# A change to a kernel

A Trainium2 kernel in raw Bass. Each change is traced through the code before it is run; then its result is given, and at the end why.

## The inputs

The reference program's inputs, by name, type and shape:

~~~text
x: float32 [16, 256, 512]
ctx_1024: float32 [16, 256, 512]
L0_attn_norm_w: float32 [512]
L0_attn_Wq: float32 [512, 512]
L0_attn_Wk: float32 [512, 512]
L0_attn_Wv: float32 [512, 512]
L0_attn_Wbeta: float32 [8, 512]
L0_attn_bbeta: float32 [8]
L0_attn_Wig: float32 [8, 512]
L0_attn_big: float32 [8]
L0_attn_Wog: float32 [8, 512]
L0_attn_bog: float32 [8]
L0_attn_Wout: float32 [512, 512]
L0_attn_bout: float32 [512]
L0_ffn_gamma: float32 [512]
L0_ffn_beta: float32 [512]
L0_ffn_gate_w: float32 [8, 512]
L0_ffn_w1: float32 [8, 512, 2048]
L0_ffn_b1: float32 [8, 2048]
L0_ffn_w2: float32 [8, 2048, 512]
L0_ffn_b2: float32 [8, 512]
~~~

## The kernel

This version passes the check below. Parts that the changes do not touch are left out, as marked.

~~~python
import math
from contextlib import ExitStack
import numpy as np
import concourse.bass as bass
from concourse import mybir
F32 = mybir.dt.float32
F32R = mybir.dt.float32r
ALU = mybir.AluOpType
ACT = mybir.ActivationFunctionType
P = 128
B, L, D = 16, 256, 512
NH, DH = 8, 64
HALF = DH // 2
NT = L // P
KC = D // P
# ... lines 16 to 22 left out
NG = 3 * NH
SCANS = {3: (0, 1), 5: (2, 3, 4), 7: (5, 6, 7)}
LOW_ROW = 32
DW = P + L
# ... lines 27 to 29 left out
class Step:
    def __init__(self, n, i=None, stride=1):
        self.n, self.i, self.stride = n, i, stride
    def __add__(self, k):
        return Step(self.n + k, self.i, self.stride)
    def __sub__(self, k):
        return self + (-k)
    def within(self, count):
        return 0 <= self.n < count
    def after(self, per, done=0):
        at = self.n * per + done
        return at if self.i is None else self.i * (self.stride * per) + at
    def pair(self, per, done=0):
        at = self.n // 2 * per + done
        return at if self.i is None else self.i * per + at
    @property
    def index(self):
        return self.after(1)
    @property
    def odd(self):
        return self.n % 2
# ... lines 51 to 59 left out
def layer_program(nc, scope, x, xT, ctx_in, norm_w, wT, wgT, bg, woutT, bout, gamma, beta, w1, b1, w2, b2,
                  rope, decay, out):
    f_dram = nc.dram_tensor("f_dram", [2, NH * L], F32, kind="Internal").ap()
    rms_dram = nc.dram_tensor("rms_dram", [2, L], F32, kind="Internal").ap()
    x2_dram = nc.dram_tensor("x2_dram", [B * NT, P, D], F32, kind="Internal").ap()
# ... lines 65 to 76 left out
    def sem(name):
        return scope.enter_context(nc.semaphore(name))
    wqkv_hi = sb("wqkv_hi", [P, KC, 3 * D], F32R)
    wqkv_lo = sb("wqkv_lo", [P, KC, 3 * D], F32R)
    wg_parts = sb("wg_parts", [P, KC, LOW_ROW + NG], F32R)
    wg_hi, wg_lo = wg_parts[:, :, 0:NG], wg_parts[:, :, LOW_ROW:]
    wout_hi = sb("wout_hi", [P, KC, D], F32R)
    wout_lo = sb("wout_lo", [P, KC, D], F32R)
    bout_all = sb("bout_all", [P, 1, D])
# ... lines 86 to 90 left out
    x_both = sb("x_both", [P, 2 * NT, D])
    c_both = sb("c_both", [P, 2 * NT, D])
    xb_both = sb("xb_both", [P, 2 * NT, D])
# ... lines 94 to 96 left out
    xT_parts = [sb(f"xT_parts{p}", [P, 2, KC, L], F32R) for p in range(2)]
    xT_hi, xT_lo = [w[:, 0] for w in xT_parts], [w[:, 1] for w in xT_parts]
    xT_raw = sb("xT_raw", [P, KC, L])
    gates = sb("gates", [NG, L])
    gates_sum = sb("gates_sum", [NG, L])
    squares = sb("squares", [P, D])
    rms_rows = sb("rms_rows", [NG, L])
    f_all = sb("f_all", [P, NH, DW])
    decays = sb("decays", [P, NH, DW])
    rot = sb("rot", [P, 2 * NT, 2 * D])
    rot_a, rot_b = [rot[:, j, :] for j in range(NT)], [rot[:, NT + j, :] for j in range(NT)]
    v_sb = [sb(f"v{p}", [P, NT, D]) for p in range(2)]
    qkT = sb("qkT", [P, 2, KC, L])
    qT, kT = qkT[:, 0], qkT[:, 1]
    probs = sb("probs", [P, 4, DW])
    yT_hi = sb("yT_hi", [P, KC, L], F32R)
    yT_lo = sb("yT_lo", [P, KC, L], F32R)
    ctx_parts = sb("ctx_parts", [P, 2 * NT, D], F32R)
    ctx_hi, ctx_lo = ctx_parts[:, 0:NT, :], ctx_parts[:, NT:2 * NT, :]
    res = sb("res", [P, NT, D])
    wg_raw = sb("wg_raw", [P, KC, NG])
    normw = sb("normw", [P, KC])
    gate_bias = sb("gate_bias", [NG, 1])
# ... lines 120 to 128 left out
    rms = sb("rms", [P, 2, NT])
    g_tok = sb("g_tok", [P, NT, NH])
    o_tok = sb("o_tok", [P, 2, NT, NH])
# ... lines 132 to 135 left out
    w_raw = [rot[:, 0:NT, :].rearrange("p j n -> p (j n)").rearrange("p (k n) -> p k n", n=D),
             rot[:, NT:2 * NT, :].rearrange("p j n -> p (j n)").rearrange("p (k n) -> p k n", n=D),
             decays[:].rearrange("p h c -> p (h c)")[:, 0:KC * D].rearrange("p (k n) -> p k n", n=D)]
    wout_raw = over("wout_raw", [P, KC, D], F32, home["ctx_parts"])
    turn = [bank(f"turn{n}") for n in range(2)]
    qk_ps = bank("qk_ps", 1024)
    v_ps = bank("v_ps")
    s_ps = bank("s_ps")
    y_ps = bank("y_ps")
    gate_ps = bank("gate_ps")
    x_in = [sem(f"x_in{p}") for p in range(2)]
    ctx_loaded = [sem(f"ctx_loaded{p}") for p in range(2)]
    w_in, tables_in, const_in = [sem(f"w_in{n}") for n in range(4)], sem("tables_in"), sem("const_in")
    rope_in = sem("rope_in")
    ident_zero, ident_made, sums_made = sem("ident_zero"), sem("ident_made"), sem("sums_made")
    w_hi, w_lo = sem("w_hi"), sem("w_lo")
# ... lines 152 to 157 stand in the diff
    gates_turned, gates_tok = sem("gates_turned"), sem("gates_tok")
    f_stored, f_in, f_cleared, decay_done = sem("f_stored"), sem("f_in"), sem("f_cleared"), sem("decay_done")
    v_mm, qk_mm, v_done, rope_done = sem("v_mm"), sem("qk_mm"), sem("v_done"), sem("rope_done")
    rot_done, qo_done = sem("rot_done"), sem("qo_done")
    qk_turned, qkT_done = sem("qk_turned"), sem("qkT_done")
    s_mm, probs_done = sem("s_mm"), sem("probs_done")
# ... lines 164 to 172 left out
    W_GATES = KC
    W_OF = {2: W_GATES + KC, 0: W_GATES + 2 * KC, 1: W_GATES + 3 * KC}
# ... lines 175 to 177 left out
    def value_bank(b, c):
        return (y_ps, s_ps)[c % 2]
    def out_banks(b):
        return y_ps, s_ps
    def memory(b):
        return qk_ps[:, 0:D], qk_ps[:, D:2 * D]
# ... lines 184 to 208 left out
    xn = later("xn", home["xT_parts0"], D, NM, F32)
# ... lines 210 to 213 left out
    b2_all = probs[:, 0:2, :].rearrange("p n c -> p (n c)")[:, 0:D].unsqueeze(1)
    hid_hi, hid_lo = [[over(f"hid_{part}{n}", [P, T], F32R, home[at] + n * T * 4)[:] for n in range(2)]
                      for part, at in (("hi", "bout_all"), ("lo", "v0"))]
    w1_raw = [later("w1_raw0", home["xT_raw"], dt=F32), later("w1_raw1", home["rot"], dt=F32)]
# ... lines 218 to 227 left out
    acc = [y_ps, s_ps, qk_ps[:, 0:D], qk_ps[:, D:2 * D]]
    up_ps = [v_ps, gate_ps]
# ... lines 230 to 255 left out
    with nc.Block() as block:
        @block.sync
        def _(sp):
            def load_x(b):
                if b.n >= 2:
                    sp.wait_ge(xb_done, (b - 2).after(1, 1))
                sp.dma_start(x_sb[b.odd][:], x[b.index].rearrange("(j p) d -> p j d", p=P)).then_inc(x_in[b.odd], 16)
            def load_xT(b):
                if b.n >= 1:
                    sp.wait_ge(xT_lo_done, (b - 1).after(1, 1))
                sp.dma_start(xT_raw[:], xT[b.index].rearrange("(k p) t -> p k t", p=P)).then_inc(xT_in, 16)
# ... lines 267 to 270 left out
            sp.dma_start(wg_raw[:], wgT.rearrange("(k p) n -> p k n", p=P)).then_inc(const_in, 16)
            sp.dma_start(gate_bias[:], bg).then_inc(const_in, 16)
            def store_rms(b):
                sp.wait_ge(rms_done, b.after(1, 1))
                for j in range(NT):
# ... lines 276 to 282 stand in the diff
                sp.dma_start(f_dram[b.odd].rearrange("(h t) -> h t", h=NH), gates[0:NH, :]).then_inc(f_stored, 16)
                sp.wait_ge(f_stored, b.after(16, 16))
                if b.n == 1:
                    sp.wait_ge(decay_done, NH)
                rows = f_dram[b.odd].rearrange("(h t) -> h t", h=NH)
                sp.dma_start(f_all[:, :, P:DW], rows.partition_broadcast(P)).then_inc(f_in, 16)
                sp.dma_start(f_all[:, :, 0:P], rows[:, P:L].partition_broadcast(P)).then_inc(f_in, 16)
# ... lines 290 to 292 left out
            sp.dma_start(rope_sb[:], rope.rearrange("(j p) c -> p j c", p=P)).then_inc(rope_in, 16)
            load_w(1)
            sp.dma_start(memory_raw[:], decay).then_inc(tables_in, 16)
            load_xT(Step(1))
            load_x(Step(1))
# ... lines 298 to 311 stand in the diff
                    load_xT(b + 2)
                if b.within(B):
                    if b.n >= 2:
                        sp.wait_ge(u_done, (b - 2).after(NT, NT))
                    sp.dma_start(c_sb[b.odd][:], ctx_in[b.index].rearrange("(j p) d -> p j d", p=P)).then_inc(ctx_loaded[b.odd], 16)
# ... lines 317 to 368 left out
            sp.wait_ge(decay_done, last.after(NH, NH))
# ... lines 370 to 387 left out
        def _(act):
            def square_x(b):
                act.wait_ge(x_in[b.odd], b.pair(16, 16))
# ... lines 391 to 393 left out
                for j in range(NT):
                    if j >= 1:
                        act.wait_ge(sumsq_done, b.after(NT, j))
                    act.activation(squares[:], x_sb[b.odd][:, j, :], ACT.Square, scale=float(D) ** -0.5,
                                   accum_out=sumsq[:, j:j + 1]).then_inc(sumsq_done, 1)
            def x_high(b):
                act.wait_ge(xT_in, b.after(16, 16))
                if b.n >= 2:
                    act.wait_ge(qk_mm, (b - 2).after(NT, NT))
                act.activation(xT_hi[b.odd], xT_raw[:], ACT.Copy).then_inc(xT_hi_done, 1)
            def scale_rope(b):
                act.wait_ge(rms_done, b.after(1, 1))
                if b.n >= 1:
                    act.wait_ge(rope_done, (b - 1).after(NT, NT))
                else:
                    act.wait_ge(rope_in, 16)
                for j in range(NT):
                    act.activation(rope_x[:, j, :], rope_sb[:, j, :], ACT.Copy,
                                   scale=rms[:, b.odd, j:j + 1]).then_inc(rope_scaled, 1)
            act.wait_ge(ident_zero, 9)
            act.activation(warm[:], one[:], ACT.Sigmoid)
            x_high(Step(0))
# ... lines 416 to 424 stand in the diff
                    else:
                        act.activation(wout_hi[:, k, :], wout_raw[:, k, :], ACT.Copy).then_inc(w_hi, 1)
            def y_high(b, c):
                act.wait_ge(y_mm, b.after(KC, c + 1))
                if b.n >= 1 and c == 0:
                    act.wait_ge(out_mm, (b - 1).after(NT, NT))
                act.activation(yT_hi[:, c, :], value_bank(b, c)[:, 0:L], ACT.Copy).then_inc(y_hi_done, 1)
            def gate_low(b):
# ... lines 433 to 435 left out
                act.activation(gates_sum[:], gate_ps[LOW_ROW:LOW_ROW + NG, 0:L], ACT.Copy).then_inc(gates_low_out, 1)
            def gate(b):
                act.wait_ge(gates_summed, b.after(1, 1))
                if b.n >= 1:
                    act.wait_ge(f_stored, (b - 1).after(16, 16))
                    if b.n >= 2:
                        act.wait_ge(decay_done, (b - 1).after(NH, NH))
                    act.wait_ge(gates_turned, (b - 1).after(1, 1))
                act.activation(gates[:], gates_sum[:], ACT.Sigmoid, bias=gate_bias[:]).then_inc(gates_done, 1)
            def keep_qkT(b, j):
                if b.n >= 1 and j == 0:
                    act.wait_ge(s_mm, (b - 1).after(NH, NH))
                for n, dst in enumerate((qT, kT)):
                    act.wait_ge(qk_turned, b.after(2 * NT, 2 * j + n + 1))
                    act.activation(dst[:, :, j * P:(j + 1) * P], turn[n][:].rearrange("p (k t) -> p k t", k=KC),
                                   ACT.Copy).then_inc(qkT_done, 1)
            def square_ctx(b):
                act.wait_ge(ctx_loaded[b.odd], b.pair(16, 16))
                if b.n == 0:
                    act.wait_ge(tables_in, 16 * 2)
                for j in range(NT):
                    c = c_sb[b.odd][:, j, :]
                    act.activation(c, c, ACT.Square, scale=shrink[:, j:j + 1]).then_inc(ctx_squared, 1)
                act.wait_ge(ctx_squared, b.after(NT, NT))
                if b.n == 0:
                    act.wait_ge(w_lo, W_OUT)
                act.activation(ctx_hi, c_sb[b.odd][:], ACT.Copy).then_inc(ctx_hi_done, 1)
            def grow_memory(b):
                for j in range(NT):
# ... lines 465 to 467 left out
                    act.activation(c_sb[b.odd][:, j, :], memory(b)[j], ACT.Identity, bias=one[:],
                                   scale=grow[:, j:j + 1]).then_inc(mem_grown, 1)
            def scale_x2(b):
                act.wait_ge(shift_done, b.after(1, 1))
                for j in range(NT):
                    act.activation(res[:, j, :], res[:, j, :], ACT.Identity, bias=shift[:, j:j + 1],
                                   scale=rstd[:, j:j + 1]).then_inc(x2_done, 1)
            def body(b):
# ... lines 476 to 492 stand in the diff
                        expert_normalize(Step(0), 0)
                    if b.n == B and c in (1, 3):
                        gelu(Step(0), c // 2)
                if b.n == -1:
# ... lines 497 to 523 stand in the diff
                e, s = slab(e, s)
                act.wait_ge(w1_in[s % 2], e.after(16 * SC // 2, 16 * (s // 2 + 1)))
                if e.i is None and e.n == 0 and s < 2:
                    act.wait_ge(qk_mm, NT * B)
                else:
                    act.wait_ge(up_mm, e.after(FC, CS * (s - 1)))
                act.activation(w1_hi[s % 2][:], w1_raw[s % 2][:], ACT.Copy).then_inc(w1_hi_done, 1)
            def split_w2(e, s):
                e, s = slab(e, s)
                act.wait_ge(w2_in[s % 2], e.after(16 * SC // 2, 16 * (s // 2 + 1)))
                if e.i is None and e.n == 0 and s < 2:
                    if s == 1:
                        act.wait_ge(out_mm, NT * B)
                else:
                    act.wait_ge(down_mm, e.after(FC, CS * (s - 1)))
                act.activation(w2_hi[s % 2][:], w2_raw[s % 2][:], ACT.Copy).then_inc(w2_hi_done, 1)
            def token_high(e, k):
# ... lines 541 to 544 left out
                act.activation(xnT_hi[e.odd][:, k, :], turn[k % 2][:], ACT.Copy).then_inc(xnT_hi_done, 1)
            def expert_normalize(e, n):
                src, dst = ((x2, xn), (e_res, e_res))[n]
# ... lines 548 to 550 left out
                elif n == 0:
                    act.wait_ge(qk_mm, NT * (B - 1))
                for m in range(NM):
                    act.activation(dst[:, m, :], src[:, m, :], ACT.Identity, bias=e_shift[n][:, m:m + 1],
# ... lines 555 to 559 left out
            def expert(e, more):
                for c in range(FC):
# ... lines 562 to 567 left out
                    if c % CS == 1 and (more or c // CS + 1 < SC):
                        split_w2(e, c // CS + 1)
# ... lines 570 to 578 left out
        def _(pool):
# ... lines 580 to 588 left out
            pool.memset(wg_parts[:, :, NG:LOW_ROW].bitcast(F32), 0.0).then_inc(wg_zero, 1)
# ... lines 590 to 592 left out
            pool.affine_select(out=diag[:, 0:P], in_=diag[:, 0:P], compare_op=ALU.not_equal, fill=1.0, base=0,
                               pattern=[[-1, P]], channel_multiplier=1).then_inc(ident_made, 1)
            pool.affine_select(out=diag[:, P:DW], in_=diag[:, P:DW], compare_op=ALU.not_equal, fill=1.0, base=0,
                               pattern=[[-1, L]], channel_multiplier=1).then_inc(ident_made, 1)
            def rms_scale(b):
                pool.wait_ge(sumsq_done, b.after(NT, NT))
# ... lines 599 to 612 stand in the diff
                if b.n >= 1:
                    pool.wait_ge(x2_done, (b - 1).after(NT, NT))
                pool.tensor_tensor(shift[:], mean_var[0][:, :, 1], ln_eps[:], ALU.add).then_inc(eps_scaled, 1)
                pool.wait_ge(eps_scaled, b.after(2, 1))
                pool.tensor_tensor(shift[:], shift[:], ln_eps[:], ALU.mult).then_inc(eps_scaled, 1)
                pool.wait_ge(eps_scaled, b.after(2, 2))
# ... lines 619 to 624 left out
                pool.tensor_tensor(shift[:], shift[:], rstd[:], ALU.mult).then_inc(shift_done, 1)
            def context_low(b):
                pool.wait_ge(ctx_hi_done, b.after(1, 1))
                if b.n >= 1:
                    pool.wait_ge(mem_mm, (b - 1).after(NT, NT))
                pool.tensor_tensor(ctx_lo, c_sb[b.odd][:], ctx_hi.bitcast(F32), ALU.subtract).then_inc(ctx_lo_done, 1)
            def rotate(b, j):
                pool.wait_ge(rope_done, b.after(NT, j + 1))
                a = rot_a[j]
                pool.tensor_tensor(a, a, rot_b[j], ALU.add).then_inc(rot_done, 1)
                pool.wait_ge(rot_done, b.after(NT, j + 1))
                q = rot_a[j][:, 0:D].rearrange("p (h d) -> p h d", h=NH)
                o = o_tok[:, b.odd, j, :].unsqueeze(2).broadcast_to([P, NH, DH])
                pool.tensor_tensor(q, q, o, ALU.mult).then_inc(qo_done, 1)
            def residual(b):
                pool.wait_ge(x_in[b.odd], b.pair(16, 16))
                if b.n == 0:
                    pool.wait_ge(tables_in, 16 * 2)
                if b.n >= 2:
# ... lines 644 to 654 stand in the diff
                if (b - 1).within(B):
# ... lines 656 to 662 stand in the diff
                if b.n == 0:
                    residual(b)
                if b.within(B):
                    rotate(b, 1)
                if (b + 1).within(B) and b.n >= 1:
                    residual(b + 1)
                if b.n == B - 1:
                    first_w1_low()
                    split_w2(Step(0), 0)
# ... lines 672 to 680 left out
            def add_b2(e):
# ... lines 682 to 688 left out
                pool.tensor_tensor(x2b[:], x2[:], b2_all[:].broadcast_to([P, NM, D]), ALU.add).then_inc(x2b_half, 1)
                pool.wait_ge(x2b_half, e.after(1, 1))
                pool.tensor_tensor(x2b[:], x2b[:], x2[:], ALU.add).then_inc(x2b_done, 1)
            def first_w1_low():
                pool.wait_ge(w1_hi_done, 1)
                pool.tensor_tensor(w1_lo[0], w1_raw[0], w1_hi[0].bitcast(F32), ALU.subtract).then_inc(w1_lo_done, 1)
            def split_w2(e, s):
                e, s = slab(e, s)
                pool.wait_ge(w2_hi_done, e.after(SC, s + 1))
                pool.tensor_tensor(w2_lo[s % 2][:], w2_raw[s % 2][:], w2_hi[s % 2][:].bitcast(F32), ALU.subtract)\
                    .then_inc(w2_lo_done, 1)
            def split_w1(e, s):
# ... lines 701 to 704 left out
                pool.tensor_tensor(w1_lo[s % 2][:], w1_raw[s % 2][:], w1_hi[s % 2][:].bitcast(F32), ALU.subtract)\
                    .then_inc(w1_lo_done, 1)
            def expert(e, more):
                if e.n >= 1:
                    expert_scale(e - 1, 1)
                for s in range(SC):
                    if more or s + 1 < SC:
                        split_w1(e, s + 1)
                        split_w2(e, s + 1)
# ... lines 714 to 727 left out
        def _(dve):
            dve.wait_ge(const_in, 16 * CONSTS)
            for k in range(KC):
                dve.wait_ge(w_hi, k + 1)
                dve.scalar_tensor_tensor(out=wg_lo[:, k, :], in0=wg_raw[:, k, :], scalar=normw[:, k:k + 1],
                                         in1=wg_hi[:, k, :].bitcast(F32), op0=ALU.mult, op1=ALU.subtract).then_inc(w_lo, 1)
            def weights_low(n, ks=range(KC)):
                for k in ks:
                    dve.wait_ge(w_hi, KC + (1, 2, 0, 3)[n] * KC + k + 1)
                    if n < 3:
                        cols = slice(n * D, (n + 1) * D)
                        dve.scalar_tensor_tensor(out=wqkv_lo[:, k, cols], in0=w_raw[n][:, k, :], scalar=normw[:, k:k + 1],
                                                 in1=wqkv_hi[:, k, cols].bitcast(F32), op0=ALU.mult,
                                                 op1=ALU.subtract).then_inc(w_lo, 1)
                    else:
                        dve.tensor_tensor(wout_lo[:, k, :], wout_raw[:, k, :], wout_hi[:, k, :].bitcast(F32),
                                          ALU.subtract).then_inc(w_lo, 1)
            def sum_gates(b):
# ... lines 746 to 755 stand in the diff
                if b.n >= 1:
                    dve.wait_ge(v_done, (b - 1).after(NT, NT))
                if b.n >= 2:
                    dve.wait_ge(qo_done, (b - 2).after(NT, NT))
                tok = gate_ps[:, L:L + NT * NG].rearrange("p (j g) -> p j g", g=NG)
                for j in range(NT):
                    dve.tensor_scalar(g_tok[:, j, :], tok[:, j, NH:2 * NH], rms[:, b.odd, j:j + 1], float(DH) ** -0.5,
                                      ALU.mult, ALU.mult).then_inc(gates_tok, 1)
                dve.tensor_copy(o_tok[:, b.odd], tok[:, :, 2 * NH:NG]).then_inc(gates_tok, 1)
            def clear_f(b):
                dve.wait_ge(f_in, b.after(32, 32))
                if b.n == 0:
                    dve.wait_ge(ident_made, 3)
                dve.memset(f_all[:, :, P:P + 1], 0.0).then_inc(f_cleared, 1)
            def scan(b, n):
                dve.wait_ge(f_cleared, b.after(1, 1))
                if b.n >= 1:
                    dve.wait_ge(probs_done, (b - 1).after(NH, n + 1))
                dve.tensor_tensor_scan(decays[:, n, :], f_all[:, n, :], diag[:], 0.0, ALU.mult, ALU.add).then_inc(decay_done, 1)
            def gate_v(b, j):
                dve.wait_ge(v_mm, b.after(NT, j + 1))
# ... lines 777 to 784 stand in the diff
                dve.wait_ge(rope_scaled, b.after(NT, j + 1))
                if b.n >= 1:
                    dve.wait_ge(qk_turned, (b - 1).after(2 * NT, 2 * NT))
                src = qk_ps[:].rearrange("p (h d) -> p h d", d=DH)
                a = rot_a[j].rearrange("p (h d) -> p h d", d=DH)
                s = rot_b[j].rearrange("p (h d) -> p h d", d=DH)
                def table(lo, hi):
                    return rope_x[:, j:j + 1, lo:hi].broadcast_to([P, 2 * NH, hi - lo])
                dve.tensor_tensor(a, src, table(0, DH), ALU.mult)
                dve.tensor_tensor(s[:, :, 0:HALF], src[:, :, HALF:DH], table(DH, DH + HALF), ALU.mult)
                dve.tensor_tensor(s[:, :, HALF:DH], src[:, :, 0:HALF], table(DH + HALF, 2 * DH), ALU.mult).then_inc(rope_done, 1)
            def weigh(b, n):
                dve.wait_ge(s_mm, b.after(NH, n + 1))
                dve.wait_ge(decay_done, b.after(NH, n + 1))
                if n >= 4:
                    dve.wait_ge(y_mm, b.after(KC, (n - 4) // 2 + 1))
                elif b.n >= 1:
                    dve.wait_ge(y_mm, (b - 1).after(KC, (n + 4) // 2 + 1))
                dve.tensor_tensor(probs[:, n % 4, :], score_banks(b)[n % 2][:, 0:DW], decays[:, n, :], ALU.mult).then_inc(probs_done, 1)
            def y_low(b, c):
                dve.wait_ge(y_hi_done, b.after(KC, c + 1))
                dve.tensor_tensor(yT_lo[:, c, :], value_bank(b, c)[:, 0:L], yT_hi[:, c, :].bitcast(F32),
                                  ALU.subtract).then_inc(y_lo_done, 1)
            def add_residual(b, j):
# ... lines 809 to 812 left out
                dve.tensor_tensor(res[:, j, :], out_banks(b)[j][:], xb[b.odd][:, j, :], ALU.add).then_inc(res_done, 1)
            def norm_stats(b, n):
# ... lines 815 to 817 left out
                elif n == 1 and b.n >= 1:
# ... lines 819 to 827 left out
            def add_memory(b):
                dve.wait_ge(mean_done[0], b.after(NT, NT))
                for j in range(NT):
                    dve.wait_ge(mem_grown, b.after(NT, j + 1))
                    dve.scalar_tensor_tensor(out=res[:, j, :], in0=res[:, j, :], scalar=mean_var[0][:, j, 0:1],
                                             in1=c_sb[b.odd][:, j, :], op0=ALU.subtract, op1=ALU.mult).then_inc(u_done, 1)
            def body(b):
                if b.n == B + 1:
                    add_memory(b - 2)
                    norm_stats(b - 2, 1)
                for n in range(NH):
                    if (b - 2).within(B) and b.n <= B and n == (b.n == B):
                        add_memory(b - 2)
                        norm_stats(b - 2, 1)
# ... lines 842 to 847 stand in the diff
                    if (b - 1).within(B) and b.n != B and n in (3, 5, 7):
                        y_low(b - 1, (n - 3) // 2)
                    if b.n == B and n in (3, 5, 7):
                        y_low(b - 1, (n - 3) // 2)
                    if b.n == B and n == 7:
                        split_hidden(Step(0), 0)
                    if b.n == B - 1 and n == 1:
                        token_stats(range(0, NM - 1))
                    if b.n == B - 1 and n == 2:
                        token_stats(range(NM - 1, NM))
                    if b.n == B - 1 and n == 4:
# ... lines 859 to 875 stand in the diff
                    y_low(b - 1, KC - 1)
                if b.within(B) and b.n != 0:
                    rope_parts(b, 1)
# ... lines 879 to 884 stand in the diff
                    split_hidden(Step(0), 1)
                if (b - 1).within(B):
                    for j in range(NT):
                        add_residual(b - 1, j)
                        if b.n == B - 1:
                            token_low(Step(0), 2 * j)
# ... lines 891 to 901 stand in the diff
                dve.wait_ge(x2_in, 16)
                for m in ms:
                    dve.bn_stats(e_stats[0][:, m, :], x2[:, m, :]).then_inc(e_stats_done[0], 1)
            def token_means():
                dve.wait_ge(e_stats_done[0], NM)
# ... lines 907 to 909 left out
            def expert_stats(e, n):
                src = (x2, e_res)[n]
                if n == 0:
                    dve.wait_ge(x2_in, e.after(16, 16))
                for m in range(NM):
                    if n == 1:
                        dve.wait_ge(e_res_done, e.after(NM, m + 1))
                    dve.bn_stats(e_stats[n][:, m, :], src[:, m, :]).then_inc(e_stats_done[n], 1)
# ... lines 918 to 921 left out
            def token_low(e, k):
                dve.wait_ge(xnT_hi_done, e.after(KC, k + 1))
                dve.tensor_tensor(xnT_lo[e.odd][:, k, :], turn[k % 2][:], xnT_hi[e.odd][:, k, :].bitcast(F32), ALU.subtract)\
                    .then_inc(xnT_lo_done, 1)
            def split_hidden(e, c):
# ... lines 927 to 929 left out
                elif not late(e, c):
# ... lines 931 to 935 left out
                dve.tensor_tensor(low, up_ps[c % 2][:], high.bitcast(F32), ALU.subtract).then_inc(hid_lo_done, 1)
# ... lines 937 to 948 left out
            def finish_norm(e, m):
                dve.wait_ge(e_rstd_done[1], e.after(1, m + 1))
                dve.tensor_scalar(e_res[:, m, :], e_res[:, m, :], e_mean_var[1][:, m, 0:1], e_rstd[1][:, m:m + 1],
                                  ALU.subtract, ALU.mult).then_inc(out_done, 1)
# ... lines 953 to 977 left out
        def _(pe):
            pe.wait_ge(ident_made, 1)
            for _ in range(WARM_UP):
                pe.matmul(gate_ps[:, 0:P], ident[:], ident[:], start=True, stop=True)
            def gate_products(b):
                if b.n == 0:
                    pe.wait_ge(w_lo, W_GATES)
# ... lines 985 to 1003 stand in the diff
                pe.wait_ge(gates_done, b.after(1, 1))
                for j in range(NT):
                    mm = pe.matmul(gate_ps[:, L + j * NG:L + (j + 1) * NG], gates[:, j * P:(j + 1) * P],
# ... lines 1007 to 1020 stand in the diff
                elif k == 0 and n == 0 and j == 0 and b.n >= 2:
# ... lines 1022 to 1029 stand in the diff
                                   k == 0, k == KC - 1)
                if k == KC - 1 and n == 2:
                    mm.then_inc(v_mm, 1)
                if k == KC - 1 and n == 1:
                    mm.then_inc(qk_mm, 1)
            def turn_qk(b, j):
                    pe.wait_ge(qo_done, b.after(NT, j + 1))
                    for n in range(2):
                        if j == 1 and b.n == B - 1 and b.i is None:
                            pe.wait_ge(xnT_lo_done, KC - 1 + n)
                        elif j == 1:
                            pe.wait_ge(qkT_done, b.after(2 * NT, n + 1))
                        elif b.n >= 1:
                            pe.wait_ge(probs_done, (b - 1).after(NH, NH))
                        else:
                            pe.wait_ge(ident_made, 3)
                        for k in range(KC):
                            mm = pe.transpose(turn[n][:, k * P:(k + 1) * P],
                                              rot_a[j][:, n * D + k * P:n * D + (k + 1) * P], ident[:])
                        mm.then_inc(qk_turned, 1)
            def scores(b, c):
                if c == 0:
                    pe.wait_ge(qkT_done, b.after(2 * NT, 2 * NT))
                if c >= 1:
                    pe.wait_ge(probs_done, b.after(NH, 2 * c))
                halves = (slice(0, DH), slice(DH, 2 * DH))
                for rows, bank in zip(halves, score_banks(b)):
                    pe.matmul(bank[:, 0:P], kT[rows, c, P:L], qT[rows, c, P:L], start=True, stop=True)
                for rows, bank in zip(halves, score_banks(b)):
                    pe.matmul(bank[:, P:DW], kT[rows, c, 0:P], qT[rows, c, 0:L], start=True, stop=True).then_inc(s_mm, 1)
            def weighted_values(b, c):
                if c >= 2:
                    pe.wait_ge(y_lo_done, b.after(KC, c - 1))
                elif c == 0 and b.n >= 1:
                    pe.wait_ge(res_done, (b - 1).after(NT, NT))
                y = value_bank(b, c)
                v = v_sb[b.odd]
                pe.wait_ge(probs_done, b.after(NH, 2 * c + 2))
                for n in (2 * c, 2 * c + 1):
                    rows = slice(n % 2 * DH, (n % 2 + 1) * DH)
                    pe.matmul(y[rows, 0:L], v[:, 0, n * DH:(n + 1) * DH], probs[:, n % 4, P:DW],
                              start=True, stop=False)
                for n in (2 * c, 2 * c + 1):
                    rows = slice(n % 2 * DH, (n % 2 + 1) * DH)
                    mm = pe.matmul(y[rows, P:L], v[:, 1, n * DH:(n + 1) * DH], probs[:, n % 4, 0:P],
                                   start=False, stop=True)
                mm.then_inc(y_mm, 1)
            def slot(b, n):
# ... lines 1078 to 1083 left out
                elif (b - 1).within(B) and (n % 2 == 0 and not (late_turn and n == 0) or late_turn and n == 1):
                    scores(b - 1, n // 2)
                if b.n == B and n % 2 == 1:
                    for k in (n // 2 * 2, n // 2 * 2 + 1):
                        up(Step(0), k // KC, k % KC)
                if (b - 1).within(B) and n in (2, 4, 6):
# ... lines 1090 to 1096 stand in the diff
                if b.n == 1 and n == 1:
                    scores(b - 1, 0)
                if (b - 1).within(B) and n == NH - 1:
                    weighted_values(b - 1, n // 2)
            def project_out(b):
                if b.n == 0:
                    pe.wait_ge(w_lo, W_OUT)
                for j in range(NT):
# ... lines 1105 to 1109 left out
                    for k in range(KC):
# ... lines 1111 to 1113 left out
                        mm = exact_product(pe, out_banks(b)[j][:], yT_hi[:, k, tok], yT_lo[:, k, tok],
                                           wout_hi[:, k, :], wout_lo[:, k, :], k == 0, k == KC - 1)
                    mm.then_inc(out_mm, 1)
# ... lines 1117 to 1131 left out
            def body(b):
                for n in range(NH):
# ... lines 1134 to 1149 left out
            def turn_tokens(e, k):
# ... lines 1151 to 1156 left out
                for m in range(NM):
                    mm = pe.transpose(turn[k % 2][:, m * P:(m + 1) * P], xn[:, m, k * P:(k + 1) * P], ident[:])
                mm.then_inc(xn_turned, 1)
            def up(e, c, k):
                s = c // CS
                if k == 0:
# ... lines 1163 to 1166 left out
                    elif c == 0:
                        pe.wait_ge(v_done, NT * B)
                    else:
                        pe.wait_ge(gates_tok, (NT + 1) * B)
# ... lines 1171 to 1173 left out
                mm = exact_product(pe, up_ps[c % 2][:], w1_hi[s % 2][:, k, cols], w1_lo[s % 2][:, k, cols],
                                   xnT_hi[e.odd][:, k, :], xnT_lo[e.odd][:, k, :], k == 0, k == KC - 1)
                if k == KC - 1:
                    mm.then_inc(up_mm, 1)
# ... lines 1178 to 1182 left out
            def down(e, c):
# ... lines 1184 to 1186 left out
                for m in range(NM):
                    if c == 0 and e.n >= 1:
                        pe.wait_ge(e_res_done, e.after(NM, m + 1 - NM))
                    elif c == 0 and m < NT:
                        pe.wait_ge(res_done, NT * (B - 1) + m + 1)
                    elif c == 0:
                        pe.wait_ge(mem_grown, NT * (B - 1) + m - NT + 1)
                    mm = down_share(e, c, m)
                mm.then_inc(down_mm, 1)
            def down_tiles(e):
                pe.wait_ge(w2_lo_done, e.after(SC, SC))
                for m in range(NM):
                    for c in range(FC - CS, FC):
                        if m == 0:
                            pe.wait_ge(hid_lo_done, e.after(FC, c + 1))
                        mm = down_share(e, c, m)
                    mm.then_inc(tile_mm, 1)
# ... lines 1204 to 1220 left out
def rope_tables():
    half = np.arange(HALF, dtype=np.float32) / np.float32(HALF)
    inv_freq = np.float32(1.0) / np.float32(THETA) ** half
    angles = np.arange(L, dtype=np.float32)[:, None] * inv_freq[None, :]
# ... lines 1225 to 1232 left out
def kernel(**inputs):
# ... lines 1234 to 1243 left out
    arrays = {
# ... lines 1245 to 1247 left out
        "bg": np.concatenate([arr(a + n) for n in ("bbeta", "big", "bog")]).reshape(NG, 1), "woutT": turned(a + "Wout"), "bout": arr(a + "bout"),
# ... lines 1249 to 1254 left out
    out = nc.dram_tensor("out_0", (B, L, D), F32, kind="ExternalOutput").ap()
# ... lines 1256 to 1258 left out
~~~

## The check

Each version is built for the chip and then run in the instruction-level simulator with its race detector on. The run must end, and the outputs must be finite and agree with the reference within bounds. A version can fail by a data race, a semaphore race, a deadlock, NaN or inf, wrong values, a read of memory that it has not written, or a refusal by the build. The simulator fills memory that was never written with NaN and refuses most reads of bytes that still belong to an earlier tile.

## Change 1, to the kernel above

~~~diff
--- before.py
+++ after.py
@@ -152,6 +152,7 @@
     sumsq_done, rms_pre, rms_done = sem("sumsq_done"), sem("rms_pre"), sem("rms_done")
     rms_stored, rms_in, rope_scaled = sem("rms_stored"), sem("rms_in"), sem("rope_scaled")
     xb_done, xT_in = sem("xb_done"), sem("xT_in")
+    first_lo_done = sem("first_lo_done")
     xT_hi_done, xT_lo_done = sem("xT_hi_done"), sem("xT_lo_done")
     gates_ps, gates_done = sem("gates_ps"), sem("gates_done")
     gates_low_out, gates_added, gates_summed, wg_zero = sem("gates_low_out"), sem("gates_added"), sem("gates_summed"), sem("wg_zero")
@@ -276,7 +277,7 @@
                     sp.dma_start(rms_dram[b.odd, j * P:(j + 1) * P].rearrange("(p a) -> p a", a=1), rms[:, b.odd, j:j + 1])\
                         .then_inc(rms_stored, 16)
             def spread_rms(b):
-                sp.wait_ge(rms_stored, (b - 1).after(32, 32))
+                sp.wait_ge(rms_stored, (b - 2).after(32, 32))
                 sp.dma_start(rms_rows[:], rms_dram[b.odd].partition_broadcast(NG)).then_inc(rms_in, 16)
             def spread_f(b):
                 sp.wait_ge(gates_done, b.after(1, 1))
@@ -298,14 +299,12 @@
             sp.dma_start(bout_all[:, 0, :], bout.partition_broadcast(P)).then_inc(tables_in, 16)
             sp.dma_start(wout_raw[:], woutT.rearrange("(k p) n -> p k n", p=P)).then_inc(w_in[3], 16)
             spread_f(Step(0))
-            store_rms(Step(1))
             sp.dma_start(gamma_sb[:], gamma).then_inc(e_const_in, 16)
             sp.dma_start(beta_sb[:], beta).then_inc(e_const_in, 16)
             sp.dma_start(b1_cols[:], b1).then_inc(e_const_in, 16)
             def body(b):
-                if (b + 1).within(B):
-                    if b.n >= 1:
-                        store_rms(b + 1)
+                if (b + 1).within(B) and b.n >= 1:
+                    store_rms(b + 1)
                     spread_rms(b + 1)
                 if (b + 2).within(B):
                     load_x(b + 2)
@@ -416,9 +415,9 @@
             act.wait_ge(const_in, 16 * CONSTS)
             for k in range(KC):
                 act.activation(wg_hi[:, k, :], wg_raw[:, k, :], ACT.Copy, scale=normw[:, k:k + 1]).then_inc(w_hi, 1)
-            def weights_high(n, ks=range(KC)):
+            def weights_high(n):
                 act.wait_ge(w_in[n], 16)
-                for k in ks:
+                for k in range(KC):
                     if n < 3:
                         act.activation(wqkv_hi[:, k, n * D:(n + 1) * D], w_raw[n][:, k, :], ACT.Copy,
                                        scale=normw[:, k:k + 1]).then_inc(w_hi, 1)
@@ -476,17 +475,20 @@
                 if (b - 1).within(B) and b.n <= B - 1:
                     keep_qkT(b - 1, 1)
                 if (b + 1).within(B) and b.n >= 0:
-                    x_high(b + 1)
+                    if b.n >= 1:
+                        x_high(b + 1)
                     square_x(b + 1)
                 if b.n == 0:
                     weights_high(3)
-                if 1 <= b.n <= B - 1:
+                if 2 <= b.n <= B - 1:
                     square_ctx(b - 1)
                 for c in range(KC):
                     if (b - 1).within(B):
                         y_high(b - 1, c)
                     if 1 <= b.n <= B - 1 and c == 0:
                         scale_rope(b)
+                    if b.n == 1 and c == 0:
+                        square_ctx(b - 1)
                     if (b - 2).within(B) and b.n <= B and c == 0:
                         scale_x2(b - 2)
                     if b.n == B - 1 and c == 2:
@@ -497,27 +499,26 @@
                     weights_high(2)
                     square_x(b + 1)
                     weights_high(0)
+                    weights_high(1)
+                    scale_rope(b + 1)
                 if b.within(B):
                     keep_qkT(b, 0)
                 if (b + 1).within(B):
                     gate_low(b + 1)
                 if b.n == -1:
-                    weights_high(1, range(0, 2))
+                    x_high(b + 2)
                 if (b + 1).within(B):
                     gate(b + 1)
-                if b.n == -1:
-                    weights_high(1, range(2, KC))
-                    scale_rope(b + 1)
                 if b.n == B - 1:
                     split_w1(Step(0), 0)
                     act.wait_ge(e_const_in, 16 * 3)
                     for k in range(KC):
                         token_high(Step(0), k)
                     keep_qkT(b, 1)
-                    split_w2(Step(0), 0)
                 if (b - 1).within(B):
                     grow_memory(b - 1)
                 if b.n == B - 1:
+                    split_w2(Step(0), 0)
                     square_ctx(b)
                     act.activation(warm[:], one[:], ACT.Gelu)
             def split_w1(e, s):
@@ -599,14 +600,17 @@
                 if b.n >= 2:
                     pool.wait_ge(rope_scaled, (b - 2).after(NT, NT))
                     pool.wait_ge(gates_tok, (b - 2).after(NT + 1, NT + 1))
-                if b.n >= 3:
-                    pool.wait_ge(rms_stored, (b - 3).after(32, 32))
                 scale = rms[:, b.odd, :]
                 pool.tensor_tensor(scale, sumsq[:], rms_eps[:], ALU.add).then_inc(rms_pre, 1)
                 pool.wait_ge(rms_pre, b.after(1, 1))
                 pool.tensor_tensor(scale, scale, minus_half[:], ALU.pow).then_inc(rms_done, 1)
             def x_low(b):
                 pool.wait_ge(xT_hi_done, b.after(1, 1))
+                if b.n == 0:
+                    for k in range(KC):
+                        pool.tensor_tensor(xT_lo[0][:, k, :], xT_raw[:, k, :], xT_hi[0][:, k, :].bitcast(F32), ALU.subtract)\
+                            .then_inc((first_lo_done, xT_lo_done)[k == KC - 1], 1)
+                    return
                 pool.tensor_tensor(xT_lo[b.odd], xT_raw[:], xT_hi[b.odd].bitcast(F32), ALU.subtract).then_inc(xT_lo_done, 1)
             def norm_scale(b):
                 pool.wait_ge(mean_done[1], b.after(NT, NT))
@@ -644,11 +648,14 @@
                     pool.wait_ge(res_done, (b - 2).after(NT, NT))
                 pool.tensor_tensor(xb[b.odd][:], x_sb[b.odd][:], bout_all[:].broadcast_to([P, NT, D]), ALU.add).then_inc(xb_done, 1)
             def body(b):
+                if b.n == -1:
+                    x_low(b + 1)
+                if b.n == 0:
+                    x_low(b + 1)
+                    rotate(b, 0)
                 if (b + 1).within(B):
-                    if b.n == -1:
-                        x_low(b + 1)
                     rms_scale(b + 1)
-                    if b.n >= 0:
+                    if b.n >= 1:
                         x_low(b + 1)
                 if (b - 2).within(B):
                     norm_scale(b - 2)
@@ -656,7 +663,7 @@
                     context_low(b - 1)
                 if b.n == 1:
                     residual(b)
-                if b.within(B):
+                if b.within(B) and b.n >= 1:
                     rotate(b, 0)
                 if b.n == B - 1:
                     expert_scale(Step(0), 0)
@@ -746,10 +753,10 @@
                 dve.wait_ge(gates_low_out, b.after(1, 1))
                 dve.tensor_tensor(gates_sum[:], gate_ps[0:NG, 0:L], gates_sum[:], ALU.add).then_inc(gates_added, 1)
                 dve.wait_ge(gates_added, b.after(1, 1))
-                if b.n == 0:
+                if b.n <= 1:
                     dve.tensor_tensor(gates_sum[:], gate_ps[0:NG, L:2 * L], gates_sum[:], ALU.mult).then_inc(gates_summed, 1)
                 else:
-                    dve.wait_ge(rms_in, (b - 1).after(16, 16))
+                    dve.wait_ge(rms_in, (b - 2).after(16, 16))
                     dve.tensor_tensor(gates_sum[:], gates_sum[:], rms_rows[:], ALU.mult).then_inc(gates_summed, 1)
             def token_gates(b):
                 dve.wait_ge(gates_turned, b.after(1, 1))
@@ -777,8 +784,9 @@
                 dve.wait_ge(gates_tok, b.after(NT + 1, NT + 1))
                 if b.n >= 2 and j == 0:
                     dve.wait_ge(y_mm, (b - 2).after(KC, KC))
+                src = y_ps if b.n == 0 and j == 1 else v_ps
                 dve.tensor_tensor(v_sb[b.odd][:, j, :].rearrange("p (h d) -> p h d", h=NH),
-                                  v_ps[:].rearrange("p (h d) -> p h d", h=NH),
+                                  src[:].rearrange("p (h d) -> p h d", h=NH),
                                   g_tok[:, j, :].unsqueeze(2).broadcast_to([P, NH, DH]), ALU.mult).then_inc(v_done, 1)
             def rope_parts(b, j):
                 dve.wait_ge(qk_mm, b.after(NT, j + 1))
@@ -842,6 +850,15 @@
                     if (b - 1).within(B) and n % 2 == 0:
                         weigh(b - 1, n)
                         weigh(b - 1, n + 1)
+                    if b.n == 1 and n == 0:
+                        scan(b - 1, 4)
+                        scan(b - 1, 5)
+                    if b.n == 1 and n == 2:
+                        scan(b - 1, 6)
+                        scan(b - 1, 7)
+                        weights_low(3)
+                    if b.n == 0 and n == 2:
+                        rope_parts(b, 0)
                     if b.within(B) and n == 2:
                         token_gates(b)
                         gate_v(b, 0)
@@ -859,17 +876,16 @@
                         token_means()
                     if b.n == 0 and n == 0:
                         dve.wait_ge(w_lo, W_OF[1])
-                    if b.within(B) and n == 3:
+                    if b.n == 0 and n == 3:
+                        gate_v(b, 1)
+                        rope_parts(b, 1)
+                        clear_f(b)
+                    if b.within(B) and n == 3 and b.n != 0:
                         rope_parts(b, 0)
-                        if b.n == 0:
-                            gate_v(b, 1)
                         clear_f(b)
-                    if b.within(B):
+                    if b.within(B) and b.n != 0:
                         for m in SCANS.get(n, ()):
-                            if b.n != 0 or m < 2:
-                                scan(b, m)
-                    if b.n == 0 and n == 3:
-                        rope_parts(b, 1)
+                            scan(b, m)
                     if b.within(B) and n == 6 and b.n != 0:
                         gate_v(b, 1)
                 if (b - 1).within(B):
@@ -879,6 +895,7 @@
                 if b.n == -1:
                     weights_low(2)
                     weights_low(0)
+                    weights_low(1)
                 if (b + 1).within(B):
                     sum_gates(b + 1)
                 if b.n == B:
@@ -891,11 +908,10 @@
                             token_low(Step(0), 2 * j + 1)
                     norm_stats(b - 1, 0)
                 if b.n == 0:
-                    for m in range(2, NH):
+                    dve.wait_ge(qo_done, b.after(NT, NT))
+                    for m in range(0, 4):
                         scan(b, m)
-                    weights_low(3)
                 if b.n == -1:
-                    weights_low(1)
                     dve.wait_ge(tables_in, 16 * 2)
                     dve.tensor_copy(sums[:].rearrange("p a t -> p (a t)"), memory_raw[:, 0:2 * P]).then_inc(sums_made, 1)
             def token_stats(ms):
@@ -985,19 +1001,26 @@
                     pe.wait_ge(wg_zero, 1)
                 else:
                     pe.wait_ge(gates_tok, (b - 1).after(NT + 1, NT + 1))
-                pe.wait_ge(xT_lo_done, b.after(1, 1))
+                if b.n >= 1:
+                    pe.wait_ge(xT_lo_done, b.after(1, 1))
                 pe.matmul(gate_ps[0:LOW_ROW + NG, 0:L], wg_parts[:, 0, :], xT_hi[b.odd][:, 0, :], start=True, stop=False)
                 for k in range(KC):
+                    if b.n == 0 and k < KC - 1:
+                        pe.wait_ge(first_lo_done, k + 1)
+                    elif b.n == 0:
+                        pe.wait_ge(xT_lo_done, 1)
                     pe.matmul(gate_ps[0:NG, 0:L], wg_hi[:, k, :], xT_lo[b.odd][:, k, :], start=False, stop=False)
                 for k in range(1, KC):
                     mm = pe.matmul(gate_ps[0:LOW_ROW + NG, 0:L], wg_parts[:, k, :], xT_hi[b.odd][:, k, :],
                                    start=False, stop=k == KC - 1)
-                if b.n >= 1:
+                if b.n == 1:
+                    rms_on_rows(b)
+                elif b.n >= 2:
                     mm.then_inc(gates_ps, 1)
-            def first_rms():
-                pe.wait_ge(rms_done, 1)
+            def rms_on_rows(b):
+                pe.wait_ge(rms_done, b.after(1, 1))
                 for j in range(NT):
-                    mm = pe.matmul(gate_ps[0:NG, L + j * P:L + (j + 1) * P], rms[:, 0, j:j + 1].broadcast_to([P, NG]),
+                    mm = pe.matmul(gate_ps[0:NG, L + j * P:L + (j + 1) * P], rms[:, b.odd, j:j + 1].broadcast_to([P, NG]),
                                    ident[:], start=True, stop=True)
                 mm.then_inc(gates_ps, 1)
             def turn_gates(b):
@@ -1007,14 +1030,17 @@
                                    ident[0:NG, 0:NG], start=True, stop=True)
                 mm.then_inc(gates_turned, 1)
             def project_share(b, g):
-                if b.n == 0 and g == KC:
-                    first_rms()
+                if b.n == 0 and g == 2 * KC:
+                    rms_on_rows(b)
+                if b.n == 0 and g == 4 * KC:
+                    turn_gates(b)
                 j, n, k = g // (3 * KC), (2, 0, 1)[g // KC % 3], g % KC
-                dst = v_ps[:] if n == 2 else qk_ps[:, n * D:(n + 1) * D]
+                spare = b.n == 0 and j == 1
+                dst = (y_ps if spare else v_ps)[:] if n == 2 else qk_ps[:, n * D:(n + 1) * D]
                 if k == 0 and n == 2 and j == 0:
                     if b.n >= 1:
                         pe.wait_ge(v_done, (b - 1).after(NT, NT))
-                elif k == 0 and n == 2:
+                elif k == 0 and n == 2 and not spare:
                     pe.wait_ge(v_done, b.after(NT, 1))
                 elif k == 0 and n == 0 and j == 0 and b.n == 1:
                     pe.wait_ge(rope_done, (b - 1).after(NT, NT))
@@ -1022,8 +1048,8 @@
                     pe.wait_ge(mem_grown, (b - 2).after(NT, NT))
                 elif k == 0 and n == 0 and j == 1:
                     pe.wait_ge(rope_done, b.after(NT, 1))
-                if b.n == 0 and k == 0 and j == 0:
-                    pe.wait_ge(w_lo, W_OF[n])
+                if b.n == 0 and j == 0:
+                    pe.wait_ge(w_lo, W_OF[n] - KC + k + 1)
                 tok = slice(j * P, (j + 1) * P)
                 mm = exact_product(pe, dst, xT_hi[b.odd][:, k, tok], xT_lo[b.odd][:, k, tok],
                                    wqkv_hi[:, k, n * D:(n + 1) * D], wqkv_lo[:, k, n * D:(n + 1) * D],
@@ -1090,7 +1116,7 @@
                     weighted_values(b - 1, n // 2 - 1)
                 if b.within(B):
                     project_share(b, 3 * n + 2)
-                    if n == 2:
+                    if n == 2 and b.n >= 1:
                         turn_gates(b)
                 if (b - 1).within(B) and late_turn and b.n >= 2 and n == 0:
                     turn_qk(b - 1, 1)
~~~

### Trace

1. The hunks, in order.
   - A new semaphore `first_lo_done` is declared.
   - `spread_rms` waits `rms_stored` at `(b - 2)` instead of `(b - 1)`.
   - On sync, `store_rms(Step(1))` goes, and store and spread now run only for batches 2 and up (`rms_dram`, `rms_rows`).
   - On scalar, `weights_high(1)` moves forward, `x_high(1)` moves into body(-1), `square_ctx(0)` moves behind `scale_rope(1)`, and the late `split_w2` moves after `grow_memory`.
   - On gpsimd, the `rms_stored` wait in `rms_scale` goes, `x_low(0)` is cut into four, and `x_low(1)` and `rotate(0, 0)` move to the top of body(0).
   - On vector, `sum_gates` uses the PSUM rms for batches 0 and 1, `gate_v(0, 1)` reads `y_ps`, the scans of batch 0 are spread out, `rope_parts(0, 0)` moves before `token_gates(0)`, and `weights_low(1)` and `weights_low(3)` move.
   - On tensor, `gate_products(0)` waits per chunk, `first_rms` becomes `rms_on_rows` for batches 0 and 1, `turn_gates(0)` moves to g = 16, and the second v share of batch 0 goes to `y_ps`.

2. rms counts. The first store is now batch 2, made in body(1), and raises `rms_stored` to 32. `spread_rms(2)` waits `(0).after(32, 32)` = 32, and `sum_gates(2)` waits `rms_in` 16. A middle trip, batch 7, waits 32·6 = 192 after stores 2..7, which is six stores. The last, batch 15, waits 32·14 = 448, after fourteen stores. The counts agree.

3. Can `rms_scale(4)` overwrite `rms[:, 0]` while the store of batch 2 still reads it, now that its wait is gone? It still has `pool.wait_ge(gates_tok, (b - 2).after(NT + 1, NT + 1))`, meaning `token_gates(2)` finished. That follows `gates_turned`, `gates_done` and `gates_summed` of batch 2, and `gates_summed` follows `rms_in` 16, which the spread raises only after `rms_stored` 32. For batch 3 there is no store of batch 1 left to overwrite. This closes through the gate chain.

4. Weights. `w_lo` reaches 4 for the gates, then 8 (n = 2), 12 (n = 0) and 16 (n = 1). PE waits `W_OF[n] - KC + k + 1`: 5..8, 9..12, 13..16. Scalar produces `w_hi` in the order 2, 0, 1, which matches the `(1, 2, 0, 3)` offsets. `weights_low(3)` now runs in vector body(1) at n = 2. `square_ctx(0)` waits `w_lo, W_OUT` after `y_high(0, 0)`, which needs only `weigh(0, 0)` and `weigh(0, 1)`, both issued at n = 0 before it. No cycle appears there.

5. First low parts. The first three of four ops raise `first_lo_done`, the fourth raises `xT_lo_done` to 1. PE waits 1, 2, 3 and then `xT_lo_done` 1, so it sees all four. `load_xT(1)` waits `xT_lo_done` 1 alone before overwriting `xT_raw`. The four ops cover the same partitions, so each core executes its share in order; the Trainium skill's GPSIMD page warns about a later instruction that reads partitions a different core wrote, which is not this case. `x_high(1)` waits `xT_in` 32 and writes `xT_parts1`; `x_low(1)` waits `xT_hi_done` 2.

6. `rms_on_rows(1)` writes `gate_ps[0:NG, L:2L]`. That region last held the turned gates of batch 0, and `gate_products(1)` waits `gates_tok` 3 before anything is written. `sum_gates` has one PSUM input beside `gates_sum`, which is legal. `rms_done` 2 comes from gpsimd after `rotate(0, 0)`, which waits only on `rope_done` 1, so PE reaches it.

7. Spare bank. Shares g = 12..15 of batch 0 write `y_ps`; `gate_v(0, 1)` waits `v_mm` 2 and reads it. `weighted_values(0, 0)` writes `y_ps` after `probs_done` 2, whose `weigh` calls come later on the vector queue. `score_banks` is left out; `scores(0, 0)` waits `qkT_done` 4, which descends from `rope_parts(0, 1)`, issued after `gate_v(0, 1)`.

8. Scans of batch 0: 0..3 at the end of body(0), 4 and 5 after `weigh(0, 1)`, 6 and 7 after `weigh(0, 3)`. `weigh(0, 3)` needs `decay_done` 4 and `weigh(0, 5)` needs 6, so every wait has an earlier producer. `spread_f(1)` waits `decay_done` 8, reached at n = 2 of body(1).

9. The order at n = 2 of vector body(0). It is now `rope_parts(0, 0)`, then `token_gates(0)`, then `gate_v(0, 0)`. The third op of `rope_parts` raises `rope_done` to 1. Gpsimd runs
   `pool.wait_ge(rope_done, b.after(NT, j + 1))`
   `pool.tensor_tensor(a, a, rot_b[j], ALU.add).then_inc(rot_done, 1)`
   `pool.wait_ge(rot_done, b.after(NT, j + 1))`
   and then multiplies by `o = o_tok[:, b.odd, j, :]`. Who has written `o_tok[:, 0, 0, :]` by then?

10. Its only printed writer is `dve.tensor_copy(o_tok[:, b.odd], tok[:, :, 2 * NH:NG])` in `token_gates(0)`. Before the change that copy came ahead of `rope_parts(0, 0)`, and `gate_v(0, 0)` waited `gates_tok` 3 between them, so `rope_done` 1 implied the copy had finished. Now `rope_done` 1 is raised before the copy is issued.

11. Does another path order them? `rotate` is printed whole and has no `gates_tok` wait. `rot_done` is gpsimd's own. Before it in gpsimd's body(0) there is only `x_low(1)`, which waits `xT_hi_done` 2. That comes from `x_high(1)`, which scalar issues before `gate(0)`, so it precedes `gates_done` 1 and hence `gates_turned`. `rope_parts(0, 0)` waits `qk_mm` 1 (g = 11) and `rope_scaled`, while `turn_gates(0)` comes at g = 16. No edge runs from the copy to the multiply.

12. What does the run show? After `rope_done` 1 vector has three small gate ops, provided `gates_turned` has arrived, while gpsimd first adds 1024 fp32 columns, about 2 µs at the Trainium skill's rates. The copy probably lands first, so the values may well be right. If `turn_gates` is late, gpsimd reads never-written bytes. Either way the accesses to `o_tok` are unordered.

13. `rotate(0, 1)` is safe: `rope_parts(0, 1)` follows `gate_v(0, 0)`, which waited `gates_tok` 3. Later batches keep the old order, with `token_gates` at n = 2 and `rope_parts(b, 0)` at n = 3. The fault is confined to batch 0, j = 0.

14. Weighing. The rms, weight, scan and bank changes close. The one fault is the gpsimd read of `o_tok[:, 0, 0, :]` against the vector write of the same bytes, unordered on every schedule. A read of unwritten bytes is only possible on some timings and ranks below it. The forecast is that the race detector reports a data race on `o_tok`.

Verdict before the run: it fails with a data race (chance of passing: 6 in 100).

### Result

The version failed with a data race.

~~~text
RaceCondition: Single-core race (core 0)
READ(o_tok_94) without proper synchronization with prior op WRITE(o_tok_94) which is DVE instruction #25, but this READ is only synchronized with DVE instructions through #22.
Prior Instruction I-2201 : DVE TensorCopy out=[dt.float32@o_tok_94_set:[[32, 128], [1, 16]]] in=[dt.float32@gate_ps_set+272:[[512, 128], [24, 2], [1, 8]]]  update:S[gates_tok]++1
Current Instruction I-1620 :  PL TensorTensor wait:S[rot_done]>=1 out=[dt.float32@rot_72_set:[[4096, 128], [1, 512]]] in=[dt.float32@rot_72_set:[[4096, 128], [1, 512]], dt.float32@o_tok_94_set:[[32, 128], [1, 8], [0, 64]]] op=AluOpType.mult  update:S[qo_done]++1
~~~

## Trying a fix

Steps 9 to 11 found this fault. The WRITE I-2201 is the `o_tok` copy in `token_gates(0)`, DVE instruction #25. The READ I-1620 is the multiply in `rotate(0, 0)`, synchronised only through DVE #22. A `gates_tok` wait before that multiply supplies the missing edge and keeps the new order.

~~~diff
--- before.py
+++ after.py
@@ -637,4 +637,6 @@
                 a = rot_a[j]
                 pool.tensor_tensor(a, a, rot_b[j], ALU.add).then_inc(rot_done, 1)
+                if b.n == 0 and j == 0:
+                    pool.wait_ge(gates_tok, b.after(NT + 1, NT + 1))
                 pool.wait_ge(rot_done, b.after(NT, j + 1))
                 q = rot_a[j][:, 0:D].rearrange("p (h d) -> p h d", h=NH)
~~~

`gates_tok` 3 is raised by the `o_tok` copy itself, so the multiply follows the write. The copy needs `turn_gates(0)` at g = 16, which needs nothing from `rotate(0, 0)`: its own addition has already followed `rope_done` 1. The risk is a left-out call of `turn_qk(0, 0)` ahead of g = 16, which would close a cycle through `qo_done`; it likely comes later. A race hidden behind this one is the other risk. Passing is likelier than not. Chance of passing: 83 in 100.

The patched version passed the check.

The run confirms that the added wait closes the race and brings no deadlock in the simulator; the patched version was not run on a chip. The forecast's place for `turn_qk(0, 0)`, marked likely, was a guess at left-out lines, and the run showed no cycle there. The patch cures the fault. The wait holds the multiply of `rotate(0, 0)` and what gpsimd issues after it, such as `rms_scale(1)`, while the addition may still run beside `token_gates(0)`. The other hunks were not tested alone.

## Why change 1 failed

A reader on another engine needs a wait, direct or through a chain of waits, that covers the write. The race detector enforces it, and the Trainium skill's architecture page calls unsynchronized access to the same memory a real hazard, so a chip could multiply by whatever those bytes held before the copy. Whether its timing would do so was not run. Before the change `gate_v(0, 0)` waited `gates_tok` 3 ahead of `rope_parts(0, 0)`.

The trace in hindsight. Steps 9 to 11 decided it: the new order, the single printed writer and the absence of any other edge.

Step 6 is false in saying `rotate(0, 0)` "waits only on `rope_done` 1": it also waits `rot_done` 1, which its own add raises.

Step 12's "probably lands first" was a guess. `turn_gates` runs at g = 16 and `qk_mm` 1 comes at g = 11, and no printed line bounds that delay. Step 7 leaned partly on the left-out `score_banks`. The pass of the patched version, with one added wait, supports the other closings for the simulator.

To carry over. When one engine's operations are reordered, list what each early semaphore increment used to imply about operations that now follow it, and check every other engine that relies on that increment, directly or through a chain, and reads what those operations write or overwrites what they read or write. Each such access needs some other ordering, or a wait of its own.
